# A change to a kernel

A Trainium2 kernel in raw Bass. Each change is traced through the code before it is run; then its result is given, and at the end why.

## The inputs

From the reference program:

~~~python
kernel_name = 'mk_gps_d1_gnn_r8_e2eb9b'
~~~

The reference program's inputs, by name, type and shape:

~~~text
x: float32 [6250, 256]
src: int32 [106250]
dst: int32 [106250]
edge_attr_64: float32 [106250, 64]
L0_gnn_u: float32 [64, 128]
L0_gnn_W1: float32 [448, 512]
L0_gnn_b1: float32 [512]
L0_gnn_W2: float32 [512, 256]
L0_gnn_b2: float32 [256]
L0_mix_Wq: float32 [4, 256, 256]
L0_mix_Wk: float32 [4, 256, 256]
L0_mix_Wv: float32 [4, 256, 256]
L0_mix_Wo: float32 [4, 256, 256]
L0_mix_bo: float32 [4, 256]
L0_mix_ln1_g: float32 [4, 256]
L0_mix_ln1_b: float32 [4, 256]
L0_mix_W1: float32 [4, 256, 1024]
L0_mix_b1: float32 [4, 1024]
L0_mix_W2: float32 [4, 1024, 256]
L0_mix_b2: float32 [4, 256]
L0_mix_ln2_g: float32 [4, 256]
L0_mix_ln2_b: float32 [4, 256]
L0_ffn_router_w: float32 [32, 256]
L0_ffn_router_b: float32 [32]
L0_ffn_W1: float32 [32, 256, 64]
L0_ffn_b1: float32 [32, 64]
L0_ffn_W2: float32 [32, 64, 256]
L0_ffn_b2: float32 [32, 256]
~~~

## The kernel

This version passes the check below. Parts that the changes do not touch are left out, as marked.

~~~python
from contextlib import ExitStack
import concourse.bass as bass
from concourse import mybir
F32 = mybir.dt.float32
F32R = mybir.dt.float32r
I32 = mybir.dt.int32
U32 = mybir.dt.uint32
ALU = mybir.AluOpType
ACT = mybir.ActivationFunctionType
AX = mybir.AxisListType.X
P = 125
TILES = 50
D = 256
KC = D // 128
PAIR = 2
GROUPS = TILES // PAIR
GT = PAIR * P
N = P * TILES
LAYERS = 4
HEADS = 8
DH = D // HEADS
FF = 4 * D
FC = FF // 128
EA = 64
EDGES = 106250
ECOL = EDGES // P
ROW = EA + 1
SEG = 512
SEGR = SEG // 128
ETILES = -(-EDGES // SEG)
ESEGS = ETILES + TILES - 1
CH = 17
CHUNKS = ECOL // CH
GH = 512
GHC = GH // 128
GLOB = 128
EXP = 32
EH = 64
YROW = D + 4
FSEGS = TILES + EXP - 1
EPS = 1e-5
LN_STEPS = 17
RSQRT_MAGIC = float(0x5f3759df)
RND = 8388608.0
ROWS_LN = LAYERS * KC
NROW = 4 * ROWS_LN + LAYERS * FC + GHC + 1
NCONST = 9 + 128 // DH
SCALE = DH ** -0.25
SORT_DVE = 13
SPARE = ETILES * SEG - EDGES
SPARE_P = SPARE // 2
def build(nc, x, src, edge_attr, u, gW1, gb1, gW2, gb2, Wq, Wk, Wv, Wo, bo, ln1_g, ln1_b, mW1, mb1, mW2, mb2,
          ln2_g, ln2_b, rw, rb, fW1, fb1, fW2, fb2, out):
    edges_sorted = nc.dram_tensor("edges_sorted", (ETILES * SEG, ROW), F32, kind="Internal").ap()
    tokens_sorted = nc.dram_tensor("tokens_sorted", (N, YROW), F32, kind="Internal").ap()
# ... lines 56 to 58 left out
    with ctx:
        def sb(name, shape, dt=F32, where=None):
            return (where or ctx).enter_context(nc.sbuf_tensor(name, shape, dt))
        def both(name, shape, where=None):
            return [sb(f"{name}_{n}", shape, F32R, where) for n in ("hi", "lo")]
        bank = [ctx.enter_context(nc.psum_tensor(f"bank{i}", [128, 512], F32)) for i in range(8)]
        PT, PQ, PQT, PM, PH0, PH1, PY, PS = bank
        PH = [PH0, PH1]
        res = sb("res", [P, TILES, YROW])
        ident = sb("ident", [128, 128])
# ... lines 69 to 75 left out
        ekind = sb("ekind", [128, ESEGS])
# ... lines 77 to 137 left out
        k_place.close()
        layers.close()
        gnn = ExitStack()
        agg = sb("agg", [P, TILES, ROW], F32, gnn)
        g1 = both("g1", [128, 3, GH], gnn)
        g2 = both("g2", [128, GHC, D], gnn)
        raw_g1 = sb("raw_g1", [128, 3, GH], F32, gnn)
        raw_g2 = sb("raw_g2", [128, GHC, D], F32, gnn)
        raw_gu = sb("raw_gu", [128, GH], F32, gnn)
        g1col = sb("g1col", [128, GHC], F32, gnn)
        gb2_b = sb("gb2_b", [P, D], F32, gnn)
        rows_in = [sb(f"rows_in{i}", [128, SEGR, ROW], F32, gnn) for i in range(4)]
        kb = sb("kb", [128, 2, SEGR], F32, gnn)
        oh = [sb(f"oh{i}", [128, SEGR, P], F32R, gnn) for i in range(2)]
        ehl = [sb(f"ehl{i}", [128, SEGR, 2 * EA + 2], F32R, gnn) for i in range(2)]
        x_in = sb("x_in", [P, 2, PAIR, D], F32, gnn)
        xn = sb("xn", [P, PAIR, D], F32, gnn)
        an = sb("an", [P, PAIR, EA], F32, gnn)
        crec = sb("crec", [P, 2, PAIR, 1], F32, gnn)
        cT = both("cT", [128, 3, GT], gnn)
        ghid = [sb(f"ghid{i}", [128, 2, GT], F32, gnn) for i in range(2)]
        ghh = [both(f"ghh{i}", [128, 2, GT], gnn) for i in range(2)]
# ... lines 160 to 186 left out
        def sems(names):
            return [ctx.enter_context(nc.semaphore(n)) for n in names.split()]
        src_loaded, x_loaded, rows_loaded, w_qk, w_vo, w_1, w_2 = sems("src_loaded x_loaded rows_loaded w_qk w_vo w_1 w_2")
# ... lines 190 to 193 left out
        sort_dve, r_table, pos_ready, f_posi = sems("sort_dve r_table pos_ready f_posi")
        key_staged, scattered0, scattered1, spare_rows, spare_written = sems("key_staged scattered0 scattered1 spare_rows spare_written")
# ... lines 196 to 203 left out
        b_x1, = sems("b_x1")
        b_H, b_gelu, b_hhi, b_hlo, b_Y, b_x2 = sems("b_H b_gelu b_hhi b_hlo b_Y b_x2")
        s_in0, s_in1, s_in2, s_in3, s_kb, s_oh, s_hi = sems("s_in0 s_in1 s_in2 s_in3 s_kb s_oh s_hi")
        s_lo, s_pe, s_add, s_add2, s_ones = sems("s_lo s_pe s_add s_add2 s_ones")
        gcol_pe, gcol_ready, n_in0, n_in1, n_xn, n_an, n_T = sems("gcol_pe gcol_ready n_in0 n_in1 n_xn n_an n_T")
        n_hi, n_lo, n_H, n_relu, n_hhi, n_hlo, n_Y, n_y = sems("n_hi n_lo n_H n_relu n_hhi n_hlo n_Y n_y")
        n_z, n_zT, n_zTs, n_log, n_top, rw_T, rw_ready = sems("n_z n_zT n_zTs n_log n_top rw_T rw_ready")
        f_bias, f_ones, f_scat, f_in0, f_in1, f_in2, f_z = sems("f_bias f_ones f_scat f_in0 f_in1 f_in2 f_z")
        f_T, f_zT, f_h, f_hs, f_hT, f_hTs, f_o = sems("f_T f_zT f_h f_hs f_hT f_hTs f_o")
        f_row, f_idx, f_out0, f_out1, f_out2 = sems("f_row f_idx f_out0 f_out1 f_out2")
        ATTR, SCATTERED, S_IN = [attr0, attr1], [scattered0, scattered1], [s_in0, s_in1, s_in2, s_in3]
        N_IN, F_IN, F_OUT = [n_in0, n_in1], [f_in0, f_in1, f_in2], [f_out0, f_out1, f_out2]
        def mm(o, left, right, start, stop):
            return nc.tensor.matmul(o, left, right, start=start, stop=stop, skip_group_check=True)
        def mm3(o, left, right, start, stop):
            (lh, ll), (rh, rl) = left, right
            mm(o, lh, rh, start, False)
            mm(o, lh, rl, False, False)
            return mm(o, ll, rh, False, stop)
        def counted(eng, value):
            if isinstance(value, int):
                return value
            register = eng.alloc_register()
            eng.reg_mov(register, value)
            return register
        def at(halves, *where):
            return [h[where] for h in halves]
        def pipeline(eng, depth, body):
            for i in range(depth):
                body(i, lambda d, i=i: d <= i)
            with eng.Fori(depth, GROUPS) as i:
                body(i, lambda d: True)
            for i in range(GROUPS, GROUPS + depth):
                body(i, lambda d, i=i: i - d < GROUPS)
        LN_LAST = 1 + 2 * LAYERS + 1
        def h_keys(l, g):
            return l * (3 * GROUPS) + g
        def h_attn(l, g):
            return l * (3 * GROUPS) + (g + GROUPS)
        def h_mlp(l, g):
            return l * (3 * GROUPS) + (g + 2 * GROUPS)
        def chunks(b, k=KC, n=GT):
            return b[:, 0:k * n].rearrange("p (k n) -> p k n", k=k)
        def pair(t, g, n=D):
            return t[:, bass.ds(g * PAIR, PAIR), 0:n]
        def f32(ap):
            return ap.bitcast(F32)
        block = ctx.enter_context(nc.Block())
        @block.sync
        def _(sp):
# ... lines 254 to 261 left out
            def weights(w, l, n):
                return w[bass.ds(l, 1), :, :].rearrange("l (k p) n -> p (l k) n", p=128)
# ... lines 264 to 291 left out
            for slot in range(2):
                sp.wait_ge(SCATTERED[slot], 16 * CH * (CHUNKS // 2))
            sp.wait_ge(spare_written, 16)
            def load_segment(n, slot):
                first = sp.value_load(efirst_i[0:1, bass.ds(n, 1)], min_val=0, max_val=(ETILES - 1) * SEG)
                if not (isinstance(n, int) and n < 4):
                    sp.wait_ge(s_lo, n - 3)
                    sp.wait_ge(s_kb, n - 3)
                sp.dma_start(rows_in[slot][:, :, :],
                             edges_sorted[bass.ds(first, SEG), :].rearrange("(p r) c -> p r c", r=SEGR)).then_inc(S_IN[slot], 16)
            for n in range(4):
                load_segment(n, n)
# ... lines 304 to 307 left out
            def load_x(g, slot):
                sp.dma_start(x_in[:, slot, :, :], x_rows[:, bass.ds(g * PAIR, PAIR), :]).then_inc(N_IN[slot], 16)
            load_x(0, 0)
            load_x(1, 1)
            with sp.Fori(1, GROUPS // 2) as q:
                for slot in range(2):
                    sp.wait_ge(n_y, 3 * (2 * q + (slot - 1)))
                    load_x(2 * q + slot, slot)
            sp.wait_ge(n_y, 3 * (GROUPS - 2))
            load_x(GROUPS - 1, 0)
            sp.wait_ge(n_top, 6 * GROUPS)
            for k in range(KC):
# ... lines 320 to 324 left out
            sp.wait_ge(f_scat, 16 * TILES)
            sp.wait_ge(r_table, 2)
            def load_tokens(n, slot):
                first = sp.value_load(ffirst_i[0:1, bass.ds(n, 1)], min_val=0, max_val=N - P)
                rows = tokens_sorted[bass.ds(first, P), :]
                if not isinstance(n, int):
                    used, placed = counted(sp, n - 2), counted(sp, 2 * (n - 2))
                    sp.wait_ge(f_row, used)
                    sp.wait_ge(f_idx, placed)
                sp.dma_start(yin[slot][:, :], rows).then_inc(F_IN[slot], 16)
# ... lines 335 to 340 left out
        def _(pool):
# ... lines 342 to 362 left out
            def load_attr(c, slot):
                pool.dma_start(stage[:, slot, :, 0:EA], edge_rows[:, bass.ds(c * CH, CH), :]).then_inc(ATTR[slot], 16)
            def scatter(q, slot):
                c = 2 * q + slot
                nc.gpsimd.tensor_copy(idx[:, slot, :], pos_i[:, bass.ds(c * CH, CH)]).then_inc(key_staged, 1)
                nc.gpsimd.tensor_copy(stage[:, slot, :, EA], src_f[:, bass.ds(c * CH, CH)]).then_inc(key_staged, 1)
                staged, loaded = counted(pool, 2 * c + 2), counted(pool, 16 * q + 16)
                pool.wait_ge(pos_ready, 1)
                pool.wait_ge(key_staged, staged)
                pool.wait_ge(ATTR[slot], loaded)
                for j in range(CH):
                    nc.gpsimd.indirect_dma_start(
                        out=edges_sorted, out_offset=bass.IndirectOffsetOnAxis(ap=idx[:, slot, j:j + 1], axis=0),
                        in_=stage[:, slot, j, :], in_offset=None).then_inc(SCATTERED[slot], 16)
            nc.gpsimd.memset(pos_f, 0.0).then_inc(e_acc, 1)
            def place(b, slot):
                pool.wait_ge(e_rank, b + 1)
                nc.gpsimd.tensor_tensor(krank[slot][:, :], krank[slot][:, :], kmask[slot][:, :], ALU.mult).then_inc(e_mul, 1)
                pool.wait_ge(e_acc, b + 1)
                pool.wait_ge(e_mul, b + 1)
                nc.gpsimd.tensor_tensor(pos_f, pos_f, krank[slot][:, :], ALU.add).then_inc(e_acc, 1)
            with pool.Fori(0, TILES // 2) as q:
                for slot in range(2):
                    place(2 * q + slot, slot)
            pool.wait_ge(pos_ready, 1)
            load_attr(0, 0)
            load_attr(1, 1)
            scatter(0, 0)
            scatter(0, 1)
            with pool.Fori(1, CHUNKS // 2) as q:
                for slot in range(2):
                    pool.wait_ge(SCATTERED[slot], 16 * CH * q)
                    load_attr(2 * q + slot, slot)
                for slot in range(2):
                    scatter(q, slot)
            nc.gpsimd.iota(res[:, :, D + 2], pattern=[[1, TILES]], base=0, channel_multiplier=TILES,
                           allow_small_or_imprecise_dtypes=True).then_inc(f_ones, 1)
            pool.wait_ge(f_ones, 1)
            pool.wait_ge(f_posi, 1)
            for t in range(TILES):
                nc.gpsimd.indirect_dma_start(
                    out=tokens_sorted, out_offset=bass.IndirectOffsetOnAxis(ap=fpos_i[:, t:t + 1], axis=0),
                    in_=res[:, t, :], in_offset=None).then_inc(f_scat, 16)
            def put(n, slot):
                rows, places = counted(pool, n + 1), counted(pool, 2 * n + 2)
                pool.wait_ge(f_scat, 16 * TILES)
                pool.wait_ge(f_row, rows)
                pool.wait_ge(f_idx, places)
                nc.gpsimd.indirect_dma_start(
                    out=out, out_offset=bass.IndirectOffsetOnAxis(ap=oidx[slot][:, :], axis=0),
                    in_=orow[slot][:, :], in_offset=None, bounds_check=N - 1, oob_is_err=False).then_inc(F_OUT[slot], 16)
# ... lines 414 to 416 left out
            for slot in range(3):
                pool.wait_ge(F_OUT[slot], 16 * (FSEGS // 3))
        @block.scalar
        def _(act):
            def ident_act(o, i, **kw):
                return nc.scalar.activation(o, i, ACT.Identity, **kw)
            def normalise(o, st, g, done):
                for j in range(PAIR):
                    t = g * PAIR + j
                    a = ident_act(o[:, j, :], res[:, bass.ds(t, 1), 0:D].rearrange("p a d -> p (a d)"),
                                  scale=st[:, bass.ds(t, 1), 0:1].rearrange("p a d -> p (a d)"),
                                  bias=st[:, bass.ds(t, 1), 1:2].rearrange("p a d -> p (a d)"))
                a.then_inc(done, 1)
            def split_hi(o, i, loaded, count, done):
                act.wait_ge(loaded, count)
                nc.scalar.copy(o, i).then_inc(done, 1)
# ... lines 433 to 446 left out
                def affine_of(col, n):
                    act.wait_ge(h_T, n + 1)
                    act.wait_ge(h_lo, n)
                    for k in range(KC):
                        a = ident_act(affine[:, k, :], chunks(PT)[:, k, :], scale=lcol[:, col + k:col + k + 1],
                                      bias=lcol[:, col + KC + k:col + KC + k + 1])
                    a.then_inc(h_aff, 1)
                def h_high(n, read, count):
                    act.wait_ge(h_aff, n + 1)
                    act.wait_ge(read, count)
                    nc.scalar.copy(hT[0][:, :, :], affine[:, :, :]).then_inc(h_hi, 1)
# ... lines 458 to 474 left out
                def key_exp(g, slot):
                    n = l * GROUPS + g
                    if not isinstance(g, int):
                        act.wait_ge(g_pe, n - 1)
                    normalise(xh[slot], lnst, g, g_xh)
                    act.wait_ge(g_dk, n + 1)
                    nc.scalar.activation(ek[:, slot, :, :], ek[:, slot, :, :], ACT.Exp, scale=SCALE).then_inc(g_ek, 1)
# ... lines 482 to 507 left out
                    def gelu(c):
                        if c >= 2 or live(3):
                            act.wait_ge(b_Y, 4 * n2 + c - 1)
                        act.wait_ge(b_H, 4 * n2 + c + 1)
                        for j in range(2):
                            a = nc.scalar.activation(hid[c % 2][:, j, :], chunks(PH[c % 2])[:, j, :], ACT.Gelu,
                                                     bias=lcol[:, 4 * KC + 2 * c + j:4 * KC + 2 * c + j + 1])
                        a.then_inc(b_gelu, 1)
                        act.wait_ge(b_gelu, 4 * n2 + c + 1)
                        nc.scalar.copy(hidh[c % 2][0][:, :, :], hid[c % 2][:, :, :]).then_inc(b_hhi, 1)
# ... lines 518 to 532 left out
            act.wait_ge(gw_raw, 80)
            nc.scalar.copy(g1[0][:, 0:2, :], raw_g1[:, 0:2, :]).then_inc(gw_hi, 1)
            nc.scalar.copy(g1[0][0:EA, 2, :], raw_g1[0:EA, 2, :]).then_inc(gw_hi, 1)
            nc.scalar.copy(g2[0][:, :, :], raw_g2[:, :, :]).then_inc(gw_hi, 1)
            act.wait_ge(rw_T, 1)
            nc.scalar.copy(rwT[:, :, :], chunks(PT, KC, EXP)).then_inc(rw_ready, 1)
            def seg_hi(n, slot, turn):
                act.wait_ge(S_IN[slot], 16 * turn + 16)
                if not (isinstance(n, int) and n < 2):
                    act.wait_ge(s_pe, n - 1)
                nc.scalar.copy(ehl[slot % 2][:, :, 0:EA], rows_in[slot][:, :, 0:EA]).then_inc(s_hi, 1)
            for n in range(4):
                seg_hi(n, n, 0)
            with act.Fori(1, ESEGS // 4) as q:
                for slot in range(4):
                    seg_hi(4 * q + slot, slot, q)
            seg_hi(ESEGS - 1, 0, ESEGS // 4)
            def graph(i, live):
                if live(0):
                    act.wait_ge(n_T, i)
                    for slot in range(2):
                        act.wait_ge(N_IN[slot], 16 * ((i + 2 - slot) // 2))
                    for j in range(PAIR):
                        xin = x_in[:, bass.ds(i % 2, 1), j, :].rearrange("p a d -> p (a d)")
                        t = i * PAIR + j
                        a = ident_act(xn[:, j, :], xin, scale=xst[:, bass.ds(t, 1), 0:1].rearrange("p a d -> p (a d)"),
                                      bias=xst[:, bass.ds(t, 1), 1:2].rearrange("p a d -> p (a d)"))
                    a.then_inc(n_xn, 1)
                if live(1):
                    for c in range(2):
                        act.wait_ge(n_H, 2 * (i - 1) + c + 1)
                        for j in range(2):
                            a = nc.scalar.activation(ghid[c][:, j, :], chunks(PH[c])[:, j, :], ACT.Relu,
                                                     bias=g1col[:, 2 * c + j:2 * c + j + 1])
                        a.then_inc(n_relu, 1)
                        act.wait_ge(n_relu, 2 * (i - 1) + c + 1)
                        nc.scalar.copy(ghh[c][0][:, :, :], ghid[c][:, :, :]).then_inc(n_hhi, 1)
                if live(0):
                    act.wait_ge(n_T, i + 1)
                    act.wait_ge(n_H, 2 * i)
                    nc.scalar.copy(cT[0][:, 0:2, :], chunks(PT)).then_inc(n_hi, 1)
                    nc.scalar.copy(cT[0][0:EA, 2, :], PS[0:EA, 0:GT]).then_inc(n_hi, 1)
            pipeline(act, 1, graph)
            act.wait_ge(ln_stats, LN_LAST + 1)
            def route(i, live):
                if live(0):
                    act.wait_ge(n_zT, i)
                    for j in range(PAIR):
                        row = res[:, bass.ds(i * PAIR + j, 1), :].rearrange("p a d -> p (a d)")
                        a = ident_act(zt[:, j, :], row[:, 0:D], scale=row[:, D:D + 1], bias=row[:, D + 1:D + 2])
                    a.then_inc(n_z, 1)
                if live(1):
                    act.wait_ge(n_zT, i)
                    act.wait_ge(n_log, i - 1)
                    nc.scalar.copy(zT[:, :, :], chunks(PQ)).then_inc(n_zTs, 1)
            pipeline(act, 1, route)
            def expert(n, slot, turn):
                act.wait_ge(F_IN[slot], 16 * turn + 16)
                act.wait_ge(f_T, n)
                y = yin[slot]
                ident_act(zs[:, :], y[:, 0:D], scale=y[:, D:D + 1], bias=y[:, D + 1:D + 2]).then_inc(f_z, 1)
                act.wait_ge(f_h, n + 1)
                act.wait_ge(f_hT, n)
                nc.scalar.activation(hs[:, :], PM[0:P, 0:EH], ACT.Relu).then_inc(f_hs, 1)
                act.wait_ge(f_hT, n + 1)
                act.wait_ge(f_o, n)
                nc.scalar.copy(hsT[0:EH, :], PQT[0:EH, 0:P]).then_inc(f_hTs, 1)
# ... lines 600 to 603 left out
        def _(dve):
            def moments(tiles, t):
                for j in range(PAIR):
                    nc.vector.bn_stats(bn[:, bass.ds(t + j, 1), :].rearrange("p a d -> p (a d)"), tiles[j]).then_inc(ln_st, 1)
            def rstd_all(o, seq):
                steps = [0]
                def step(instruction):
                    instruction.then_inc(ln_step, 1)
                    steps[0] += 1
                def stepped(n=None):
                    dve.wait_ge(ln_step, LN_STEPS * seq + (n or steps[0]))
                two_mean, half_diff, m2, diff2, var_sum, var = (lnt[:, r, :] for r in range(6))
                dve.wait_ge(ln_st, TILES * (seq + 1))
                step(nc.vector.tensor_tensor(two_mean, bn[:, :, 1], bn[:, :, 4], ALU.add))
                step(nc.vector.tensor_tensor(half_diff, bn[:, :, 1], bn[:, :, 4], ALU.subtract))
                step(nc.vector.tensor_tensor(m2, bn[:, :, 2], bn[:, :, 5], ALU.add))
                stepped(2)
                step(nc.vector.tensor_tensor(diff2, half_diff, half_diff, ALU.mult))
                stepped()
                step(nc.vector.scalar_tensor_tensor(out=var_sum, in0=diff2, scalar=D / 4.0, in1=m2, op0=ALU.mult, op1=ALU.add))
                stepped()
                step(nc.vector.tensor_scalar(var, var_sum, 1.0 / D, EPS, ALU.mult, ALU.add))
                stepped()
                step(nc.vector.tensor_scalar(lnt_i[:, :], var.bitcast(I32), 1, None, ALU.logical_shift_right))
                stepped()
                y = lnt[:, 6, :]
                step(nc.vector.tensor_scalar(y.bitcast(I32), lnt_i[:, :], -1.0, RSQRT_MAGIC, ALU.mult, ALU.add))
                for r in range(3):
                    vy, h, y_next = lnt[:, 7, :], lnt[:, 8, :], (lnt[:, 9, :], lnt[:, 6, :], o[:, :, 0])[r]
                    stepped()
                    step(nc.vector.tensor_tensor(vy, var, y, ALU.mult))
                    stepped()
                    step(nc.vector.scalar_tensor_tensor(out=h, in0=vy, scalar=-0.5, in1=y, op0=ALU.mult, op1=ALU.mult))
                    stepped()
                    step(nc.vector.scalar_tensor_tensor(out=y_next, in0=h, scalar=1.5, in1=y, op0=ALU.add, op1=ALU.mult))
                    y = y_next
                stepped()
                assert steps[0] == LN_STEPS
                nc.vector.scalar_tensor_tensor(out=o[:, :, 1], in0=two_mean, scalar=-0.5, in1=o[:, :, 0],
                                               op0=ALU.mult, op1=ALU.mult).then_inc(ln_stats, 1)
            def tile_rows(t, g):
                return [t[:, bass.ds(g * PAIR + j, 1), 0:D].rearrange("p a d -> p (a d)") for j in range(PAIR)]
            def split_lo(o, i, hi, count, done):
                dve.wait_ge(done[0], count)
                nc.vector.tensor_tensor(o, i, f32(hi), ALU.subtract).then_inc(done[1], 1)
# ... lines 649 to 723 left out
            def add_rows(g, what, done):
                nc.vector.tensor_tensor(pair(res, g), pair(res, g), what, ALU.add).then_inc(done, 1)
            def h_low(n):
                dve.wait_ge(h_hi, n + 1)
                nc.vector.tensor_tensor(hT[1][:, :, :], affine[:, :, :], f32(hT[0][:, :, :]), ALU.subtract).then_inc(h_lo, 1)
            def kind_mask(b, slot):
                if not (isinstance(b, int) and b < 2):
                    dve.wait_ge(e_acc, b)
                nc.vector.tensor_scalar(kmask[slot][:, :], tile_of, iota_seg[0:P, bass.ds(b, 1)], None, ALU.is_equal).then_inc(e_mask, 1)
            def kind_rank(b, slot):
                dve.wait_ge(e_mask, b + 1)
                nc.vector.tensor_tensor_scan(krank[slot][:, :], ones[0:P, 0:1].to_broadcast((P, ECOL)), kmask[slot][:, :],
                                             base[:, bass.ds(b, 1)], ALU.mult, ALU.add).then_inc(e_rank, 1)
# ... lines 737 to 746 left out
                def keys(i, live):
                    if live(1):
                        h_low(h_keys(l, i - 1))
                    if live(2):
                        n = l * GROUPS + (i - 2)
                        dve.wait_ge(a_ks, n + 1)
                        dve.wait_ge(a_max, n)
                        nc.vector.tensor_tensor(kmax[:, :, :], kmax[:, :, :], pair(ksb, i - 2), ALU.max).then_inc(a_max, 1)
# ... lines 755 to 765 left out
                def key_exp(g, slot):
                    n = l * GROUPS + g
                    if not isinstance(g, int):
                        dve.wait_ge(g_esum, n - 1)
                        dve.wait_ge(g_pe, n - 1)
                    nc.vector.tensor_tensor(ek[:, slot, :, :], pair(ksb, g), mbc[:, :].unsqueeze(1).to_broadcast((P, PAIR, D)),
                                            ALU.subtract).then_inc(g_dk, 1)
                def add_exp(g, slot):
                    n = l * GROUPS + g
                    dve.wait_ge(g_ek, n + 1)
                    dve.wait_ge(g_esum, n)
                    nc.vector.tensor_tensor(esum[:, :, :], esum[:, :, :], ek[:, slot, :, :], ALU.add).then_inc(g_esum, 1)
# ... lines 778 to 846 left out
                    def hid_lo(c):
                        dve.wait_ge(b_hhi, 4 * n2 + c + 1)
                        nc.vector.tensor_tensor(hidh[c % 2][1][:, :, :], hid[c % 2][:, :, :], f32(hidh[c % 2][0][:, :, :]),
                                                ALU.subtract).then_inc(b_hlo, 1)
# ... lines 851 to 886 left out
            dve.wait_ge(ln_stats, LN_LAST)
            nc.vector.memset(agg[:, :, :], 0.0).then_inc(s_ones, 1)
            for i in range(2):
                nc.vector.memset(f32(ehl[i][:, :, EA:EA + 2]), 1.0).then_inc(s_ones, 1)
            dve.wait_ge(gw_hi, 3)
            nc.vector.tensor_tensor(g1[1][:, 0:2, :], raw_g1[:, 0:2, :], f32(g1[0][:, 0:2, :]), ALU.subtract).then_inc(gw_lo, 1)
            nc.vector.tensor_tensor(g1[1][0:EA, 2, :], raw_g1[0:EA, 2, :], f32(g1[0][0:EA, 2, :]), ALU.subtract).then_inc(gw_lo, 1)
            nc.vector.tensor_tensor(g2[1][:, :, :], raw_g2[:, :, :], f32(g2[0][:, :, :]), ALU.subtract).then_inc(gw_lo, 1)
            dve.wait_ge(gcol_pe, 1)
            nc.vector.tensor_tensor(g1col[:, :], PS[:, 0:2 * GHC:2], cols[:, NROW - 1 - GHC:NROW - 1], ALU.add).then_inc(gcol_ready, 1)
            dve.wait_ge(s_ones, 3)
            def seg_add(n, par):
                tile = dve.value_load(ekind_i[0:1, bass.ds(n, 1)], min_val=0, max_val=TILES - 1)
                o = agg[:, bass.ds(tile, 1), :].rearrange("p a c -> p (a c)")
                ps = [PS, PM][par][0:P, 0:2 * EA + 2]
                dve.wait_ge(s_pe, n + 1)
                dve.wait_ge(s_add2, n)
                nc.vector.tensor_tensor(o, o, ps[:, 0:EA + 1], ALU.add).then_inc(s_add, 1)
                dve.wait_ge(s_add, n + 1)
                nc.vector.tensor_tensor(o[:, 0:EA], o[:, 0:EA], ps[:, EA + 2:2 * EA + 2], ALU.add).then_inc(s_add2, 1)
            def seg_prep(n, slot, turn):
                par = slot % 2
                dve.wait_ge(S_IN[slot], 16 * turn + 16)
                nc.vector.tensor_scalar(kb[:, par, :], rows_in[slot][:, :, EA], ekind[:, bass.ds(n, 1)], None,
                                        ALU.subtract).then_inc(s_kb, 1)
                dve.wait_ge(s_kb, n + 1)
                if not (isinstance(n, int) and n < 2):
                    dve.wait_ge(s_pe, n - 1)
                for j in range(SEGR):
                    a = nc.vector.tensor_scalar(oh[par][:, j, :], iota_node[:, :], kb[:, par, j:j + 1], None, ALU.is_equal)
                a.then_inc(s_oh, 1)
                dve.wait_ge(s_hi, n + 1)
                nc.vector.tensor_tensor(ehl[par][:, :, EA + 2:2 * EA + 2], rows_in[slot][:, :, 0:EA],
                                        f32(ehl[par][:, :, 0:EA]), ALU.subtract).then_inc(s_lo, 1)
            for n in range(4):
                seg_prep(n, n, 0)
                if n > 0:
                    seg_add(n - 1, (n - 1) % 2)
            with dve.Fori(1, ESEGS // 4) as q:
                for slot in range(4):
                    seg_prep(4 * q + slot, slot, q)
                    seg_add(4 * q + (slot - 1), (slot - 1) % 2)
            seg_prep(ESEGS - 1, 0, ESEGS // 4)
            seg_add(ESEGS - 2, 1)
            seg_add(ESEGS - 1, 0)
            dve.wait_ge(s_add2, ESEGS)
            def graph(i, live):
                if live(0):
                    sums = pair(agg, i, ROW)
                    dve.wait_ge(n_T, i)
                    nc.vector.tensor_scalar(crec[:, 0, :, :], sums[:, :, EA:ROW], 1.0, None, ALU.max).then_inc(n_an, 1)
                    dve.wait_ge(n_an, 3 * i + 1)
                    nc.vector.reciprocal(crec[:, 1, :, :], crec[:, 0, :, :]).then_inc(n_an, 1)
                    dve.wait_ge(n_an, 3 * i + 2)
                    nc.vector.tensor_tensor(an[:, :, :], sums[:, :, 0:EA], crec[:, 1, :, :].to_broadcast((P, PAIR, EA)), ALU.mult).then_inc(n_an, 1)
                if live(1):
                    for c in range(2):
                        dve.wait_ge(n_hhi, 2 * (i - 1) + c + 1)
                        nc.vector.tensor_tensor(ghh[c][1][:, :, :], ghid[c][:, :, :], f32(ghh[c][0][:, :, :]), ALU.subtract).then_inc(n_hlo, 1)
                if live(0):
                    dve.wait_ge(n_hi, 2 * i + 2)
                    nc.vector.tensor_tensor(cT[1][:, 0:2, :], chunks(PT), f32(cT[0][:, 0:2, :]), ALU.subtract).then_inc(n_lo, 1)
                    nc.vector.tensor_tensor(cT[1][0:EA, 2, :], PS[0:EA, 0:GT], f32(cT[0][0:EA, 2, :]), ALU.subtract).then_inc(n_lo, 1)
                if live(1):
                    g = i - 1
                    dve.wait_ge(n_Y, g + 1)
                    add_rows(g, PY[0:P, :].rearrange("p (j d) -> p j d", j=PAIR), n_y)
                    dve.wait_ge(n_y, 3 * g + 1)
                    add_rows(g, x_in[:, bass.ds(g % 2, 1), :, :].rearrange("p a j d -> p (a j) d"), n_y)
                    dve.wait_ge(n_y, 3 * g + 2)
                    add_rows(g, gb2_b[:, :].unsqueeze(1).to_broadcast((P, PAIR, D)), n_y)
                    added = counted(dve, 3 * g + 3)
                    dve.wait_ge(x_loaded, 16)
                    dve.wait_ge(n_y, added)
                    moments(tile_rows(res, g), g * PAIR)
            pipeline(dve, 1, graph)
            rstd_all(res[:, :, D:D + 2], LN_LAST)
            with dve.Fori(0, GROUPS) as g:
                dve.wait_ge(n_log, g + 1)
                dve.wait_ge(n_top, 6 * g)
                nc.vector.tensor_tensor(logit[:, :, :], PM[0:P, 0:PAIR * EXP].rearrange("p (j e) -> p j e", j=PAIR),
                                        rb_b[:, :].unsqueeze(1).to_broadcast((P, PAIR, EXP)), ALU.add).then_inc(n_top, 1)
                biased, found = counted(dve, 6 * g + 1), counted(dve, 6 * g + 3)
                dve.wait_ge(rw_raw, 32)
                dve.wait_ge(n_top, biased)
                for j in range(PAIR):
                    nc.vector.max(best[:, j, :], logit[:, j, :]).then_inc(n_top, 1)
                dve.wait_ge(rw_raw, 32)
                dve.wait_ge(n_top, found)
                for j in range(PAIR):
                    nc.vector.max_index(besti[:, j, :], best[:, j, :], logit[:, j, :]).then_inc(n_top, 1)
                dve.wait_ge(n_top, 6 * g + 5)
                nc.vector.tensor_copy(res[:, bass.ds(g * PAIR, PAIR), D + 3], besti[:, :, 0]).then_inc(n_top, 1)
            dve.wait_ge(n_top, 6 * GROUPS)
            nc.vector.tensor_copy(fexp[:, :], res[:, :, D + 3]).then_inc(e_conv, 1)
            dve.wait_ge(e_conv, 6)
            count_kinds(fexp[:, :], fscr[0][:, :], EXP, P, FSEGS, fkind, fkind_i, ffirst_i, 1)
# ... lines 984 to 1003 left out
        def _(pe):
            def transposes(o, i, n, k=KC):
                for j in range(PAIR):
                    for c in range(k):
                        a = nc.tensor.transpose(o[0:128, c, j * n:(j + 1) * n], i[:, j, c * 128:(c + 1) * 128], ident[0:n, 0:n])
                return a
# ... lines 1010 to 1024 left out
            def xhat_T(n):
                pe.wait_ge(h_xh, n + 1)
                pe.wait_ge(h_aff, n)
                transposes(chunks(PT), xh[0], P).then_inc(h_T, 1)
# ... lines 1029 to 1050 left out
                def weighted(g, slot):
                    n = l * GROUPS + g
                    pe.wait_ge(g_ek, n + 1)
                    pe.wait_ge(g_xh, n + 1)
                    for j in range(PAIR):
                        for k in range(KC):
                            a = mm(PQT[:, k * D:(k + 1) * D], xh[slot][:, j, k * 128:(k + 1) * 128], ek[:, slot, j, :],
                                   isinstance(g, int) and g == 0 and j == 0 and k == 0, False)
                    a.then_inc(g_pe, 1)
# ... lines 1060 to 1109 left out
                    def up(c):
                        if c >= 2 or live(3):
                            pe.wait_ge(b_gelu, 4 * n2 + c - 1)
                        for m in range(2):
                            for k in range(KC):
                                a = mm3(chunks(PH[c % 2])[:, m, :], at(w1, slice(None), k, slice((2 * c + m) * 128, (2 * c + m + 1) * 128)),
                                        at(hT, slice(None), k, slice(None)), k == 0, k == KC - 1)
                        a.then_inc(b_H, 1)
                    def down(c, n):
                        pe.wait_ge(b_hlo, 4 * n + c + 1)
                        for m in range(2):
                            for j in range(PAIR):
                                a = mm3(PY[0:P, j * D:(j + 1) * D], at(hidh[c % 2], slice(None), m, slice(j * P, (j + 1) * P)),
                                        at(w2, slice(None), 2 * c + m, slice(None)), c == 0 and m == 0 and j == 0, False)
                        a.then_inc(b_Y, 1)
# ... lines 1125 to 1150 left out
            pe.wait_ge(gcol_ready, 1)
            pe.wait_ge(s_ones, 3)
            def segment(n, par):
                pe.wait_ge(s_oh, n + 1)
                pe.wait_ge(s_lo, n + 1)
                if not (isinstance(n, int) and n < 2):
                    pe.wait_ge(s_add2, n - 1)
                for j in range(SEGR):
                    a = mm([PS, PM][par][0:P, 0:2 * EA + 2], oh[par][:, j, :], ehl[par][:, j, :], j == 0, j == SEGR - 1)
                a.then_inc(s_pe, 1)
            for n in range(4):
                segment(n, n % 2)
            with pe.Fori(1, ESEGS // 4) as q:
                for slot in range(4):
                    segment(4 * q + slot, slot % 2)
            segment(ESEGS - 1, 0)
            pe.wait_ge(gw_lo, 3)
            pe.wait_ge(s_add2, ESEGS)
            pe.wait_ge(rw_ready, 1)
            def graph(i, live):
                if live(0):
                    pe.wait_ge(n_xn, i + 1)
                    pe.wait_ge(n_an, 3 * i + 3)
                    pe.wait_ge(n_lo, 2 * i)
                    transposes(chunks(PT), xn, P)
                    for j in range(PAIR):
                        a = nc.tensor.transpose(PS[0:EA, j * P:(j + 1) * P], an[:, j, :], ident[0:P, 0:P])
                    a.then_inc(n_T, 1)
                if live(1):
                    g = i - 1
                    pe.wait_ge(n_lo, 2 * g + 2)
                    for c in range(2):
                        for m in range(2):
                            hc = slice((2 * c + m) * 128, (2 * c + m + 1) * 128)
                            for k in range(3):
                                rows = slice(0, 128 if k < 2 else EA)
                                a = mm3(chunks(PH[c])[:, m, :], at(g1, rows, k, hc), at(cT, rows, k, slice(None)), k == 0, k == 2)
                        a.then_inc(n_H, 1)
                    pe.wait_ge(n_y, 3 * g)
                    for c in range(2):
                        pe.wait_ge(n_hlo, 2 * g + c + 1)
                        for m in range(2):
                            for j in range(PAIR):
                                a = mm3(PY[0:P, j * D:(j + 1) * D], at(ghh[c], slice(None), m, slice(j * P, (j + 1) * P)),
                                        at(g2, slice(None), 2 * c + m, slice(None)), c == 0 and m == 0 and j == 0, False)
                    a.then_inc(n_Y, 1)
            pipeline(pe, 1, graph)
            def route(i, live):
                if live(0):
                    pe.wait_ge(n_z, i + 1)
                    pe.wait_ge(n_zTs, i)
                    transposes(chunks(PQ), zt, P).then_inc(n_zT, 1)
                if live(1):
                    g = i - 1
                    pe.wait_ge(n_zTs, g + 1)
                    pe.wait_ge(n_top, 6 * g)
                    for j in range(PAIR):
                        for k in range(KC):
                            a = mm(PM[0:P, j * EXP:(j + 1) * EXP], zT[:, k, j * P:(j + 1) * P], rwT[:, k, :], k == 0, k == KC - 1)
                    a.then_inc(n_log, 1)
# ... lines 1211 to 1237 left out
INPUTS = ["x", "src", "edge_attr_64", "L0_gnn_u", "L0_gnn_W1", "L0_gnn_b1", "L0_gnn_W2", "L0_gnn_b2", "L0_mix_Wq", "L0_mix_Wk",
# ... lines 1239 to 1241 left out
def kernel(**inputs):
# ... lines 1243 to 1247 left out
    for name in INPUTS:
        a = np.ascontiguousarray(inputs[name])
        arrays[f"in_{name}"] = a
        args.append(nc.dram_tensor(f"in_{name}", a.shape, mybir.dt.from_np(a.dtype), kind="ExternalInput").ap())
    args.append(nc.dram_tensor("nodes_out", (N, D), F32, kind="ExternalOutput").ap())
# ... lines 1253 to 1256 left out
~~~

## The check

Each version is built for the chip and then run in the instruction-level simulator with its race detector on. The run must end, and the outputs must be finite and agree with the reference within bounds. A version can fail by a data race, a semaphore race, a deadlock, NaN or inf, wrong values, a read of memory that it has not written, or a refusal by the build. The simulator fills memory that was never written with NaN and refuses most reads of bytes that still belong to an earlier tile.

## Change 1, to the kernel above

~~~diff
--- before.py
+++ after.py
@@ -138,7 +138,7 @@
         k_place.close()
         layers.close()
         gnn = ExitStack()
-        agg = sb("agg", [P, TILES, ROW], F32, gnn)
+        agg = sb("agg", [P, TILES, 2 * EA + 2], F32, gnn)
         g1 = both("g1", [128, 3, GH], gnn)
         g2 = both("g2", [128, GHC, D], gnn)
         raw_g1 = sb("raw_g1", [128, 3, GH], F32, gnn)
@@ -153,6 +153,7 @@
         x_in = sb("x_in", [P, 2, PAIR, D], F32, gnn)
         xn = sb("xn", [P, PAIR, D], F32, gnn)
         an = sb("an", [P, PAIR, EA], F32, gnn)
+        asum = sb("asum", [P, PAIR, EA], F32, gnn)
         crec = sb("crec", [P, 2, PAIR, 1], F32, gnn)
         cT = both("cT", [128, 3, GT], gnn)
         ghid = [sb(f"ghid{i}", [128, 2, GT], F32, gnn) for i in range(2)]
@@ -204,9 +205,9 @@
         b_x1, = sems("b_x1")
         b_H, b_gelu, b_hhi, b_hlo, b_Y, b_x2 = sems("b_H b_gelu b_hhi b_hlo b_Y b_x2")
         s_in0, s_in1, s_in2, s_in3, s_kb, s_oh, s_hi = sems("s_in0 s_in1 s_in2 s_in3 s_kb s_oh s_hi")
-        s_lo, s_pe, s_add, s_add2, s_ones = sems("s_lo s_pe s_add s_add2 s_ones")
+        s_lo, s_pe, s_add, s_ones = sems("s_lo s_pe s_add s_ones")
         gcol_pe, gcol_ready, n_in0, n_in1, n_xn, n_an, n_T = sems("gcol_pe gcol_ready n_in0 n_in1 n_xn n_an n_T")
-        n_hi, n_lo, n_H, n_relu, n_hhi, n_hlo, n_Y, n_y = sems("n_hi n_lo n_H n_relu n_hhi n_hlo n_Y n_y")
+        n_hi, n_lo, n_H, n_relu, n_hhi, n_hlo, n_Y, n_x, n_y = sems("n_hi n_lo n_H n_relu n_hhi n_hlo n_Y n_x n_y")
         n_z, n_zT, n_zTs, n_log, n_top, rw_T, rw_ready = sems("n_z n_zT n_zTs n_log n_top rw_T rw_ready")
         f_bias, f_ones, f_scat, f_in0, f_in1, f_in2, f_z = sems("f_bias f_ones f_scat f_in0 f_in1 f_in2 f_z")
         f_T, f_zT, f_h, f_hs, f_hT, f_hTs, f_o = sems("f_T f_zT f_h f_hs f_hT f_hTs f_o")
@@ -311,9 +312,11 @@
             load_x(1, 1)
             with sp.Fori(1, GROUPS // 2) as q:
                 for slot in range(2):
-                    sp.wait_ge(n_y, 3 * (2 * q + (slot - 1)))
+                    sp.wait_ge(n_x, 2 * (2 * q + (slot - 1)) - 1)
+                    sp.wait_ge(n_xn, 2 * q + (slot - 1))
                     load_x(2 * q + slot, slot)
-            sp.wait_ge(n_y, 3 * (GROUPS - 2))
+            sp.wait_ge(n_x, 2 * (GROUPS - 2) - 1)
+            sp.wait_ge(n_xn, GROUPS - 2)
             load_x(GROUPS - 1, 0)
             sp.wait_ge(n_top, 6 * GROUPS)
             for k in range(KC):
@@ -395,6 +398,31 @@
                     load_attr(2 * q + slot, slot)
                 for slot in range(2):
                     scatter(q, slot)
+            pool.wait_ge(r_table, 1)
+            pool.wait_ge(s_ones, 3)
+            def seg_low(n, slot, turn):
+                par = slot % 2
+                loaded, highs = counted(pool, 16 * turn + 16), counted(pool, n + 1)
+                tile = ekind[:, bass.ds(n, 1)].to_broadcast((128, SEGR))
+                if not (isinstance(n, int) and n < 2):
+                    used = counted(pool, n - 1)
+                    pool.wait_ge(spare_written, 16)
+                    pool.wait_ge(S_IN[slot], loaded)
+                    pool.wait_ge(s_oh, used)
+                else:
+                    pool.wait_ge(S_IN[slot], loaded)
+                nc.gpsimd.tensor_tensor(kb[:, par, :], rows_in[slot][:, :, EA], tile, ALU.subtract).then_inc(s_kb, 1)
+                if not (isinstance(n, int) and n < 2):
+                    pool.wait_ge(s_pe, n - 1)
+                pool.wait_ge(s_hi, highs)
+                nc.gpsimd.tensor_tensor(ehl[par][:, :, EA + 2:2 * EA + 2], rows_in[slot][:, :, 0:EA],
+                                        f32(ehl[par][:, :, 0:EA]), ALU.subtract).then_inc(s_lo, 1)
+            for n in range(4):
+                seg_low(n, n, 0)
+            with pool.Fori(1, ESEGS // 4) as q:
+                for slot in range(4):
+                    seg_low(4 * q + slot, slot, q)
+            seg_low(ESEGS - 1, 0, ESEGS // 4)
             nc.gpsimd.iota(res[:, :, D + 2], pattern=[[1, TILES]], base=0, channel_multiplier=TILES,
                            allow_small_or_imprecise_dtypes=True).then_inc(f_ones, 1)
             pool.wait_ge(f_ones, 1)
@@ -548,6 +576,20 @@
                     seg_hi(4 * q + slot, slot, q)
             seg_hi(ESEGS - 1, 0, ESEGS // 4)
             def graph(i, live):
+                if live(2):
+                    for c in range(2):
+                        act.wait_ge(n_H, 2 * (i - 2) + c + 1)
+                        if live(3):
+                            act.wait_ge(n_hlo, 2 * (i - 3) + c + 1)
+                        for j in range(2):
+                            a = nc.scalar.activation(ghid[c][:, j, :], chunks(PH[c])[:, j, :], ACT.Relu,
+                                                     bias=g1col[:, 2 * c + j:2 * c + j + 1])
+                        a.then_inc(n_relu, 1)
+                if live(1):
+                    act.wait_ge(n_T, i)
+                    act.wait_ge(n_H, 2 * (i - 1))
+                    nc.scalar.copy(cT[0][:, 0:2, :], chunks(PT)).then_inc(n_hi, 1)
+                    nc.scalar.copy(cT[0][0:EA, 2, :], PS[0:EA, 0:GT]).then_inc(n_hi, 1)
                 if live(0):
                     act.wait_ge(n_T, i)
                     for slot in range(2):
@@ -558,21 +600,13 @@
                         a = ident_act(xn[:, j, :], xin, scale=xst[:, bass.ds(t, 1), 0:1].rearrange("p a d -> p (a d)"),
                                       bias=xst[:, bass.ds(t, 1), 1:2].rearrange("p a d -> p (a d)"))
                     a.then_inc(n_xn, 1)
-                if live(1):
+                if live(2):
                     for c in range(2):
-                        act.wait_ge(n_H, 2 * (i - 1) + c + 1)
-                        for j in range(2):
-                            a = nc.scalar.activation(ghid[c][:, j, :], chunks(PH[c])[:, j, :], ACT.Relu,
-                                                     bias=g1col[:, 2 * c + j:2 * c + j + 1])
-                        a.then_inc(n_relu, 1)
-                        act.wait_ge(n_relu, 2 * (i - 1) + c + 1)
+                        act.wait_ge(n_relu, 2 * (i - 2) + c + 1)
+                        if live(3):
+                            act.wait_ge(n_Y, 2 * (i - 3) + c + 1)
                         nc.scalar.copy(ghh[c][0][:, :, :], ghid[c][:, :, :]).then_inc(n_hhi, 1)
-                if live(0):
-                    act.wait_ge(n_T, i + 1)
-                    act.wait_ge(n_H, 2 * i)
-                    nc.scalar.copy(cT[0][:, 0:2, :], chunks(PT)).then_inc(n_hi, 1)
-                    nc.scalar.copy(cT[0][0:EA, 2, :], PS[0:EA, 0:GT]).then_inc(n_hi, 1)
-            pipeline(act, 1, graph)
+            pipeline(act, 3, graph)
             act.wait_ge(ln_stats, LN_LAST + 1)
             def route(i, live):
                 if live(0):
@@ -898,68 +932,64 @@
             def seg_add(n, par):
                 tile = dve.value_load(ekind_i[0:1, bass.ds(n, 1)], min_val=0, max_val=TILES - 1)
                 o = agg[:, bass.ds(tile, 1), :].rearrange("p a c -> p (a c)")
-                ps = [PS, PM][par][0:P, 0:2 * EA + 2]
                 dve.wait_ge(s_pe, n + 1)
-                dve.wait_ge(s_add2, n)
-                nc.vector.tensor_tensor(o, o, ps[:, 0:EA + 1], ALU.add).then_inc(s_add, 1)
-                dve.wait_ge(s_add, n + 1)
-                nc.vector.tensor_tensor(o[:, 0:EA], o[:, 0:EA], ps[:, EA + 2:2 * EA + 2], ALU.add).then_inc(s_add2, 1)
-            def seg_prep(n, slot, turn):
+                dve.wait_ge(s_add, n)
+                nc.vector.tensor_tensor(o, o, [PS, PM][par][0:P, 0:2 * EA + 2], ALU.add).then_inc(s_add, 1)
+            def seg_prep(n, slot):
                 par = slot % 2
-                dve.wait_ge(S_IN[slot], 16 * turn + 16)
-                nc.vector.tensor_scalar(kb[:, par, :], rows_in[slot][:, :, EA], ekind[:, bass.ds(n, 1)], None,
-                                        ALU.subtract).then_inc(s_kb, 1)
                 dve.wait_ge(s_kb, n + 1)
                 if not (isinstance(n, int) and n < 2):
                     dve.wait_ge(s_pe, n - 1)
                 for j in range(SEGR):
                     a = nc.vector.tensor_scalar(oh[par][:, j, :], iota_node[:, :], kb[:, par, j:j + 1], None, ALU.is_equal)
                 a.then_inc(s_oh, 1)
-                dve.wait_ge(s_hi, n + 1)
-                nc.vector.tensor_tensor(ehl[par][:, :, EA + 2:2 * EA + 2], rows_in[slot][:, :, 0:EA],
-                                        f32(ehl[par][:, :, 0:EA]), ALU.subtract).then_inc(s_lo, 1)
             for n in range(4):
-                seg_prep(n, n, 0)
+                seg_prep(n, n)
                 if n > 0:
                     seg_add(n - 1, (n - 1) % 2)
             with dve.Fori(1, ESEGS // 4) as q:
                 for slot in range(4):
-                    seg_prep(4 * q + slot, slot, q)
+                    seg_prep(4 * q + slot, slot)
                     seg_add(4 * q + (slot - 1), (slot - 1) % 2)
-            seg_prep(ESEGS - 1, 0, ESEGS // 4)
+            seg_prep(ESEGS - 1, 0)
             seg_add(ESEGS - 2, 1)
             seg_add(ESEGS - 1, 0)
-            dve.wait_ge(s_add2, ESEGS)
+            dve.wait_ge(s_add, ESEGS)
             def graph(i, live):
+                if live(4):
+                    g = i - 4
+                    dve.wait_ge(n_x, 2 * g + 2)
+                    dve.wait_ge(n_Y, 2 * g + 2)
+                    add_rows(g, PY[0:P, :].rearrange("p (j d) -> p j d", j=PAIR), n_y)
                 if live(0):
-                    sums = pair(agg, i, ROW)
+                    for slot in range(2):
+                        dve.wait_ge(N_IN[slot], 16 * ((i + 2 - slot) // 2))
+                    add_rows(i, x_in[:, bass.ds(i % 2, 1), :, :].rearrange("p a j d -> p (a j) d"), n_x)
+                    sums = pair(agg, i, 2 * EA + 2)
+                    dve.wait_ge(n_an, 4 * i)
+                    nc.vector.tensor_scalar(crec[:, 0, :, :], sums[:, :, EA:EA + 1], 1.0, None, ALU.max).then_inc(n_an, 1)
+                    nc.vector.tensor_tensor(asum[:, :, :], sums[:, :, 0:EA], sums[:, :, EA + 2:2 * EA + 2], ALU.add).then_inc(n_an, 1)
+                    dve.wait_ge(n_an, 4 * i + 1)
+                    nc.vector.reciprocal(crec[:, 1, :, :], crec[:, 0, :, :]).then_inc(n_an, 1)
+                    dve.wait_ge(n_an, 4 * i + 3)
                     dve.wait_ge(n_T, i)
-                    nc.vector.tensor_scalar(crec[:, 0, :, :], sums[:, :, EA:ROW], 1.0, None, ALU.max).then_inc(n_an, 1)
-                    dve.wait_ge(n_an, 3 * i + 1)
-                    nc.vector.reciprocal(crec[:, 1, :, :], crec[:, 0, :, :]).then_inc(n_an, 1)
-                    dve.wait_ge(n_an, 3 * i + 2)
-                    nc.vector.tensor_tensor(an[:, :, :], sums[:, :, 0:EA], crec[:, 1, :, :].to_broadcast((P, PAIR, EA)), ALU.mult).then_inc(n_an, 1)
+                    nc.vector.tensor_tensor(an[:, :, :], asum[:, :, :], crec[:, 1, :, :].to_broadcast((P, PAIR, EA)), ALU.mult).then_inc(n_an, 1)
+                    dve.wait_ge(n_x, 2 * i + 1)
+                    add_rows(i, gb2_b[:, :].unsqueeze(1).to_broadcast((P, PAIR, D)), n_x)
+                if live(4):
+                    added = counted(dve, i - 3)
+                    dve.wait_ge(x_loaded, 16)
+                    dve.wait_ge(n_y, added)
+                    moments(tile_rows(res, i - 4), (i - 4) * PAIR)
                 if live(1):
-                    for c in range(2):
-                        dve.wait_ge(n_hhi, 2 * (i - 1) + c + 1)
-                        nc.vector.tensor_tensor(ghh[c][1][:, :, :], ghid[c][:, :, :], f32(ghh[c][0][:, :, :]), ALU.subtract).then_inc(n_hlo, 1)
-                if live(0):
-                    dve.wait_ge(n_hi, 2 * i + 2)
+                    dve.wait_ge(n_hi, 2 * i)
                     nc.vector.tensor_tensor(cT[1][:, 0:2, :], chunks(PT), f32(cT[0][:, 0:2, :]), ALU.subtract).then_inc(n_lo, 1)
                     nc.vector.tensor_tensor(cT[1][0:EA, 2, :], PS[0:EA, 0:GT], f32(cT[0][0:EA, 2, :]), ALU.subtract).then_inc(n_lo, 1)
-                if live(1):
-                    g = i - 1
-                    dve.wait_ge(n_Y, g + 1)
-                    add_rows(g, PY[0:P, :].rearrange("p (j d) -> p j d", j=PAIR), n_y)
-                    dve.wait_ge(n_y, 3 * g + 1)
-                    add_rows(g, x_in[:, bass.ds(g % 2, 1), :, :].rearrange("p a j d -> p (a j) d"), n_y)
-                    dve.wait_ge(n_y, 3 * g + 2)
-                    add_rows(g, gb2_b[:, :].unsqueeze(1).to_broadcast((P, PAIR, D)), n_y)
-                    added = counted(dve, 3 * g + 3)
-                    dve.wait_ge(x_loaded, 16)
-                    dve.wait_ge(n_y, added)
-                    moments(tile_rows(res, g), g * PAIR)
-            pipeline(dve, 1, graph)
+                if live(2):
+                    for c in range(2):
+                        dve.wait_ge(n_hhi, 2 * (i - 2) + c + 1)
+                        nc.vector.tensor_tensor(ghh[c][1][:, :, :], ghid[c][:, :, :], f32(ghh[c][0][:, :, :]), ALU.subtract).then_inc(n_hlo, 1)
+            pipeline(dve, 4, graph)
             rstd_all(res[:, :, D:D + 2], LN_LAST)
             with dve.Fori(0, GROUPS) as g:
                 dve.wait_ge(n_log, g + 1)
@@ -1154,7 +1184,7 @@
                 pe.wait_ge(s_oh, n + 1)
                 pe.wait_ge(s_lo, n + 1)
                 if not (isinstance(n, int) and n < 2):
-                    pe.wait_ge(s_add2, n - 1)
+                    pe.wait_ge(s_add, n - 1)
                 for j in range(SEGR):
                     a = mm([PS, PM][par][0:P, 0:2 * EA + 2], oh[par][:, j, :], ehl[par][:, j, :], j == 0, j == SEGR - 1)
                 a.then_inc(s_pe, 1)
@@ -1165,36 +1195,40 @@
                     segment(4 * q + slot, slot % 2)
             segment(ESEGS - 1, 0)
             pe.wait_ge(gw_lo, 3)
-            pe.wait_ge(s_add2, ESEGS)
+            pe.wait_ge(s_add, ESEGS)
             pe.wait_ge(rw_ready, 1)
             def graph(i, live):
-                if live(0):
-                    pe.wait_ge(n_xn, i + 1)
-                    pe.wait_ge(n_an, 3 * i + 3)
-                    pe.wait_ge(n_lo, 2 * i)
-                    transposes(chunks(PT), xn, P)
-                    for j in range(PAIR):
-                        a = nc.tensor.transpose(PS[0:EA, j * P:(j + 1) * P], an[:, j, :], ident[0:P, 0:P])
-                    a.then_inc(n_T, 1)
-                if live(1):
-                    g = i - 1
+                if live(2):
+                    g = i - 2
                     pe.wait_ge(n_lo, 2 * g + 2)
                     for c in range(2):
+                        if live(3):
+                            pe.wait_ge(n_relu, 2 * g + c - 1)
                         for m in range(2):
                             hc = slice((2 * c + m) * 128, (2 * c + m + 1) * 128)
                             for k in range(3):
                                 rows = slice(0, 128 if k < 2 else EA)
                                 a = mm3(chunks(PH[c])[:, m, :], at(g1, rows, k, hc), at(cT, rows, k, slice(None)), k == 0, k == 2)
                         a.then_inc(n_H, 1)
-                    pe.wait_ge(n_y, 3 * g)
+                if live(1):
+                    pe.wait_ge(n_xn, i)
+                    pe.wait_ge(n_an, 4 * i)
+                    pe.wait_ge(n_lo, 2 * i - 2)
+                    transposes(chunks(PT), xn, P)
+                    for j in range(PAIR):
+                        a = nc.tensor.transpose(PS[0:EA, j * P:(j + 1) * P], an[:, j, :], ident[0:P, 0:P])
+                    a.then_inc(n_T, 1)
+                if live(3):
+                    g = i - 3
+                    pe.wait_ge(n_y, g)
                     for c in range(2):
                         pe.wait_ge(n_hlo, 2 * g + c + 1)
                         for m in range(2):
                             for j in range(PAIR):
                                 a = mm3(PY[0:P, j * D:(j + 1) * D], at(ghh[c], slice(None), m, slice(j * P, (j + 1) * P)),
                                         at(g2, slice(None), 2 * c + m, slice(None)), c == 0 and m == 0 and j == 0, False)
-                    a.then_inc(n_Y, 1)
-            pipeline(pe, 1, graph)
+                        a.then_inc(n_Y, 1)
+            pipeline(pe, 3, graph)
             def route(i, live):
                 if live(0):
                     pe.wait_ge(n_z, i + 1)
~~~

### Trace

1. Hunks in order.
- `agg` widens from 65 to 130 columns; `asum` is new.
- `s_add2` goes, `n_x` comes.
- SP: `load_x` waits on `n_x`, `n_xn` instead of `n_y`.
- Pool: new `seg_low` writes `kb` and the low half of `ehl`; waits `r_table`, `s_ones`, `S_IN`, `s_oh`, `s_pe`, `s_hi`.
- ACT `graph`: reordered, depth 3, new waits `n_hlo`, `n_Y`.
- DVE: `seg_add` is one add; `seg_prep` keeps only `oh`; `graph` has depth 4, `n_an` counts 4 a group, `n_x` 2, `n_y` 1.
- PE: `s_add` replaces `s_add2`; `graph` has depth 3, `n_Y` counts 2 a group.

2. Constants. ETILES = 208, ESEGS = 257, GROUPS = 25. `pipeline` runs steps 0 to 24 + depth, and `live(d)` holds when group i - d lies in 0..24. Growth: `agg` 13000 to 26000 bytes, `asum` 512. The total cannot be formed from the printed lines.

3. Pool operands. `kb`, `rows_in`, `ekind`, `ehl` are all SBUF, so GpSimd's lack of a PSUM port does not matter. Each Pool instruction reads bytes written by a DMA, ACT or DVE under a semaphore, not by the previous Pool instruction. The writer of `ekind` lies in `count_kinds`, left out; `pool.wait_ge(r_table, 1)` is the wait offered for it.

4. Segment loop, buffers.
- `kb[par]` of n overwrites that of n-2, read by DVE's `oh` compares: `pool.wait_ge(s_oh, used)` with used = n-1 means segments 0..n-2 are done. For n = 2 that is 1, for n = 256 it is 255.
- Low `ehl[par]`: `pool.wait_ge(s_pe, n - 1)` covers the matmuls of n-2, and `s_hi >= n+1` covers the high half.
- `rows_in[slot]` reload of n: SP waits `s_lo, s_kb >= n-3`. Both now come from Pool alone, and `s_lo` of n-4 follows `s_hi` of n-4, so ACT's read is covered.
- Bank reuse: `pe.wait_ge(s_add, n - 1)`; `agg` chain: `dve.wait_ge(s_add, n)`. Columns 0:130 of the bank are all written by the matmul, and `agg` is zeroed over its full width.
- Cycle? Pool n needs `s_oh` n-1 and `s_pe` n-1; DVE runs prep(n), add(n-1); PE n needs `s_add` n-1, produced after prep(n-1). Each of these needs points to a lower index, and the needs within one segment run one way, from the load to PE. Pool's `f_posi` wait comes after the segment loop.

5. Memory reuse. `gnn` buffers are allocated after `layers.close()`. Pool's first write to `kb` follows `s_ones >= 3`, which DVE raises after `ln_stats >= LN_LAST`, the same gate DVE had. Closed by that wait.

6. SP and `x_in`. Load of G = 2q+slot waits `n_x >= 2(G-1)-1` and `n_xn >= G-1`. The x add of group g brings `n_x` to 2g+1; for g = G-2 that is 2G-3, a match. For G = 2: `n_x >= 1`, `n_xn >= 1`. For G = 24 the last lines wait `n_x >= 45`, `n_xn >= 23`, which agrees with 2·24-3 and 24-1. DVE step i waits both slots at `16 * ((i + 2 - slot) // 2)`: i = 2 needs 32 on slot 0 (groups 0, 2) and 16 on slot 1. Load i needs only step i-2, so no cycle. A later load on the slot needs step i itself, so the count is unambiguous.

7. Step order across engines. PE step i: H(i-2), T(i-1), Y(i-3). ACT step i: relu(i-2), cT high(i-1), xn(i), ghh high(i-2). DVE step i: PY add(i-4), `an`(i), moments(i-4), cT low(i-1), ghh low(i-2).
- H(i-2) needs `n_lo >= 2i-2`, from DVE step i-1.
- T(i-1) needs `n_xn >= i` and `n_an >= 4i`, from step i-1.
- Y(i-3) needs `n_y >= i-3`, the PY add of group i-4 at the head of DVE step i, which needs Y(i-4) from PE step i-1; and `n_hlo` of i-3 from DVE step i-1.
- DVE's `n_T >= i` needs T(i-1) in PE step i, which needs nothing from DVE step i. ACT step i needs H(i-2), T(i-1) and Y(i-3); Y(i-3) needs only the head of DVE step i.
No cycle exists. Tail: step 25 has T(24) with `n_xn >= 25`, `n_an >= 100`; step 27 has Y(24); DVE step 28 adds group 24 at `n_Y >= 50`.

8. `cT[0]` (ACT, group i-1). Readers of group i-2: H, covered by `n_H >= 2(i-1)`, and DVE's low subtract, covered because H(i-2) waited `n_lo >= 2i-2`. `cT[1]` is rewritten after `n_hi >= 2i`, which follows the same `n_H` wait. PT and PS are rewritten after `n_lo >= 2i-2`, and DVE reads them only after both ACT copies have completed, so no two engines share those banks.

9. PH[c]. H(g, c) waits `n_relu >= 2g+c-1`, the relu of (g-1, c): g = 1, c = 0 gives 1; g = 24, c = 1 gives 48 = 2·23+1+1. `live(3)` at step 2 is false, correct for g = 0; at steps 25 and 26 it is true. Relu on PH0 overlaps matmuls on PH1, a different bank.

10. `ghid[c]`, `ghh[c]`. Relu of g waits `n_hlo >= 2(g-1)+c+1`, DVE's read of g-1, which followed ACT's copy of g-1. `ghh[c][0]` waits `n_Y >= 2(g-1)+c+1`, now raised per c on the last matmul; the Trainium skill's page "PSUM — Partial Sum Buffer" states that matmuls complete in program order. `ghh[c][1]` follows through `n_hhi`.

11. PY. Y(g) starts after `n_y >= g`; DVE reads after `n_Y >= 2g+2`. The single `start` flag and its disjoint column groups are unchanged, and nothing else writes PY in between.

12. DVE same-engine chains. `crec[0]` and `asum` are rewritten after `n_an >= 4i`. Is `n_an >= 4i+1` ambiguous, with the max and the `asum` add both in flight? Both increments come from the Vector queue, which the same PSUM page calls strict FIFO, with increments firing on completion; the first belongs to the max. `4i+3` needs all three. `an` waits `n_T >= i`, as does `xn`.

13. `res`. Order per group: x add, bias add after `n_x >= 2i+1`, PY add after `n_x >= 2g+2`, moments after `n_y >= g+1` (i-3 with g = i-4). At step i the x add touches tiles of group i, the PY add those of i-4: disjoint. `bn` rows are per tile and still number 50. The first x add follows `ln_stats >= LN_LAST`. Only the order of the fp32 sums changes, and (high sum + low sum) × reciprocal equals the earlier value up to rounding.

14. Weighing. No certain fault was found. The riskiest new accesses are Pool's write to `kb`, closed by `pool.wait_ge(s_oh, used)`, and ACT's write to `ghh[c][0]`, closed by `act.wait_ge(n_Y, 2 * (i - 3) + c + 1)`. Open matters are the extra 13.5 KB of SBUF, the unseen `r_table` increment, and the `n_an` wait of step 12. The forecast is a pass.

Verdict before the run: it passes the check (chance of passing: 66 in 100).

### Result

The version passed the check.

## Why change 1 passed

A near version failed with a data race:

~~~text
RaceCondition: Single-core race (core 0)
WRITE(asum) without proper synchronization with prior op READ(asum) which is DVE instruction #4123, but this WRITE is only synchronized with DVE instructions through #4122.
Prior Instruction I-4070 : DVE TensorTensor wait:S[n_T]>=0 out=[dt.float32@an_set:[[128, 125], [1, 128]]] in=[dt.float32@asum_set:[[128, 125], [1, 128]], dt.float32@crec_set+2:[[4, 125], [1, 2], [0, 64]]] op=AluOpType.mult  update:S[n_an]++1
[cut]
~~~

From that version to this one:

~~~diff
--- before.py
+++ after.py
@@ -967,4 +967,5 @@
                     add_rows(i, x_in[:, bass.ds(i % 2, 1), :, :].rearrange("p a j d -> p (a j) d"), n_x)
                     sums = pair(agg, i, 2 * EA + 2)
+                    dve.wait_ge(n_an, 4 * i)
                     nc.vector.tensor_scalar(crec[:, 0, :, :], sums[:, :, EA:EA + 1], 1.0, None, ALU.max).then_inc(n_an, 1)
                     nc.vector.tensor_tensor(asum[:, :, :], sums[:, :, 0:EA], sums[:, :, EA + 2:2 * EA + 2], ALU.add).then_inc(n_an, 1)
~~~

The version holds because each reused buffer in the deeper pipeline has a wait on its last reader. The easiest place to break was the new `asum`. It has one copy: DVE writes it in step i, and reads it in the multiply into `an` that ends the step's `n_an` chain. That multiply gives the fourth increment, so `n_an` stands at 4(i-1)+4 = 4i once the multiply of step i-1 has completed. `dve.wait_ge(n_an, 4 * i)` holds the next write of `asum` until then.

The near version lacks only that line. The message names the pair: `WRITE(asum)` against `READ(asum)`, the prior instruction I-4070 with `out` in `an_set` and update `S[n_an]++1`. The write was synchronized through #4122, the read is #4123. This is step 0's multiply (`wait:S[n_T]>=0`), likely against step 1's add. Step 1's earlier waits, on `N_IN`, do not cover it.

The deciding rule comes from the message: for this write after a read on DVE, a wait or an explicit drain is needed; program order does not count. The Trainium skill's page "VectorE: DVE Perf Modes" measures stale data for a same-engine read after a write; whether this order harms the chip was not run.

The original kernel had no `asum`; there `dve.wait_ge(n_T, i)` stood before the chain and followed PE's `n_an` wait.

The trace in hindsight. Step 12 decided it: "`crec[0]` and `asum` are rewritten after `n_an >= 4i`" names the line whose absence made the near version race. Step 14 did not rank it among the riskiest accesses. The result settles step 14's open doubts for the check: the added 13,512 bytes per partition (13,000 + 512) fit, Pool's `r_table` wait is met and the detector found no race on the `ekind` read (whether `r_table` or `s_ones` orders it is not shown), and `n_an >= 4i+1` raised no semaphore race. Steps 2, 3 and 5 rested on left-out lines: the space total, the writer of `ekind`, and the earlier users of the reused bytes.

To carry over. When a change adds a single-copy scratch buffer that one engine writes and reads in every loop step, or moves a wait that stood at the head of such a chain, find the semaphore wait between the last read of step i-1 and the first write of step i. The race detector did not accept program order on DVE for that pair.
